# A change to a kernel

A Trainium2 kernel in raw Bass. Each change is traced through the code before it is run; then its result is given, and at the end why.

## The inputs

From the reference program:

~~~python
kernel_name = 'mk_adj_preln_d2_adj_r2_1d5219'
_drawn_inputs = setup_inputs
def setup_inputs(seed: int=0):
    np.random.seed(seed)
    _w = jnp.asarray
    def _rec_inputs():
        import jax
        import jax.numpy as jnp
        _gk = jax.random.key(seed)
        x = -0.0002928 + 1 * jax.random.normal(jax.random.fold_in(_gk, 1), (2048, 256), jnp.float32)
        _a = jax.random.bernoulli(jax.random.fold_in(_gk, 2), 0.0078125, (2048, 2048))
        _a = jnp.logical_or(_a, jnp.swapaxes(_a, -1, -2))
        _a = jnp.logical_or(_a, jnp.eye(2048, dtype=bool))
        _af = _a.astype(jnp.float32)
        _af = _af * jax.random.uniform(jax.random.fold_in(_gk, 3), (2048, 2048), jnp.float32, 0.05, 1000000000.0)
        adj = _af
        return (x, adj)
    x, adj = _rec_inputs()
    def _L0_gnn_setup():
        import jax, jax.numpy as jnp
        import numpy as np
        N_HEADS = 4
        N_HIDDEN = 256
        SLOPE = 0.01
        NEG = -1000000000.0
        key = jax.random.key(seed)
        k1, k2, k3, k4 = jax.random.split(key, 4)
        N, F_IN = (4096, 256)
        h = jax.random.normal(k1, (N, F_IN), dtype=jnp.float32)
        W = jax.random.normal(k2, (F_IN, N_HIDDEN * N_HEADS), dtype=jnp.float32) * 0.05
        a = jax.random.normal(k3, (N_HEADS, 2 * N_HIDDEN, 1), dtype=jnp.float32) * 0.05
        adj_mat = jnp.where(jax.random.uniform(k4, (N, N)) < 0.01, 0.0, NEG).astype(jnp.float32)
        return {'h': h, 'adj_mat': adj_mat, 'W': W, 'a': a}
    _L0_gnn_all = _L0_gnn_setup()
    _L0_gnn_in = {k: v for k, v in _L0_gnn_all.items() if k in ('W', 'a')}
    del _L0_gnn_all
    def _L1_gnn_setup():
        import jax, jax.numpy as jnp
        import numpy as np
        N = 4096
        F_IN = 256
        F_OUT = 256
        DENSITY = 0.01
        key = jax.random.key(seed)
        k_x, k_adj, k_w, k_b = jax.random.split(key, 4)
        input_features = jax.random.normal(k_x, (N, F_IN), dtype=jnp.float32)
        adj = (jax.random.uniform(k_adj, (N, N)) < DENSITY).astype(jnp.float32)
        idx = jnp.arange(N)
        adj = adj.at[idx, idx].set(1.0)
        W = jax.random.normal(k_w, (F_IN, F_OUT), dtype=jnp.float32) / np.sqrt(F_IN)
        b = jax.random.normal(k_b, (F_OUT,), dtype=jnp.float32) * 0.01
        return {'input_features': input_features, 'adj': adj, 'W': W, 'b': b}
    _L1_gnn_all = _L1_gnn_setup()
    _L1_gnn_in = {k: v for k, v in _L1_gnn_all.items() if k in ('W', 'b')}
    del _L1_gnn_all
    return {'x': x, 'adj': adj, 'L0_gnn_W': _L0_gnn_in['W'], 'L0_gnn_a': _L0_gnn_in['a'], 'L1_gnn_W': _L1_gnn_in['W'], 'L1_gnn_b': _L1_gnn_in['b']}
def setup_inputs(seed=0):
    import zlib
    import numpy as np
    out = dict(_drawn_inputs(seed))
    spreads = {}
    factors = {'L1_gnn_b': 6.897}
    for name, (base, spread) in spreads.items():
        noise = np.random.default_rng([zlib.crc32(name.encode()), seed]).standard_normal(out[name].shape)
        drawn = base * np.exp(spread * noise) if base else spread * noise
        out[name] = jnp.asarray(drawn.astype(out[name].dtype))
    for name, factor in factors.items():
        out[name] = (out[name] * factor).astype(out[name].dtype)
    return out
~~~

## The kernel

This version passes the check below. Parts that the changes do not touch are left out, as marked.

~~~python
from contextlib import ExitStack
import concourse.bass as bass
from concourse import mybir
P = 128
N = 2048
F = 256
HEADS = 4
NB = N // P
FK = F // P
UNITS = NB * HEADS
CH = NB // 2
BUFS = 4
BANK = 512
SLOPE = 0.01
EPS = 1e-5
P_SCALE = 2.0 ** 15
H_SCALE = 2.0 ** 11
W_SCALE = 2.0 ** 15
HT_SCALE = 2.0 ** -19
OUT_SCALE = 1.0 / (HEADS * P_SCALE * H_SCALE * W_SCALE * HT_SCALE)
def gnn_kernel(nc, x, adj, w0, a0, w1, b1, out):
# ... lines 22 to 24 left out
    bf16 = mybir.dt.bfloat16
    u16 = mybir.dt.uint16
# ... lines 27 to 36 stand in the diff
        return t.rearrange("(c p t) f -> p c t f", p=P, t=2)
    ctx = ExitStack()
    with ctx:
        where = {"": (nc.sbuf_base + 31) // 32 * 32}
        def size(shape, dt):
            n = 1
            for s in shape[1:]:
# ... lines 44 to 51 left out
        def alias(name, shape, dt, over, skip=0):
            return nc.alloc_sbuf_tensor_at(name, shape, dt, offset=where[over] + skip)
        D = place("dst_rows", [P, HEADS, N], fp32)
        AT = place("mask_t", [P, NB, CH, P, 2], u8)
        H = place("h_w_split", [P, HEADS, NB, 2 * F], fp16)
# ... lines 57 to 60 left out
        TA = place("probs_hi_t", [P, 2, NB, P], fp16)
        TB = place("probs_lo_t", [P, 2, NB, P], fp16)
# ... lines 63 to 66 left out
        DP = place("dst_pieces", [P, BANK], bf16)
        ident = place("ident", [P, P], fp32)
        src = place("src_bias", [P, UNITS], fp32)
        SEL = place("pick_rows", [P, HEADS], bf16)
# ... lines 71 to 77 left out
        out_scale = column(1)
# ... lines 79 to 81 left out
        late1, late2 = column(1), column(1)
        w_scale = column(1)
        MRL = alias("mask_rows_last", [P, N], u8, "adj_rows", 3 * N)
        def mask_slot(b):
            return AT[:, bass.ds(b, 1), :, :, :].rearrange("p b c i t -> p (b c i t)")
        HT1 = alias("h1_t", [P, FK, P], fp32, "x1_norm")
# ... lines 88 to 103 stand in the diff
        o += 4 * NB
        RS = alias("x_rstd", [P, NB], fp32, "x1_norm", o)
        o += 4 * NB
        MB = alias("x_bias", [P, NB], fp32, "x1_norm", o)
        o += 4 * NB
        WM = alias("w_max", [P, 8], fp32, "x1_norm", o)
        o += 4 * 8
        ST = alias("x_stats", [P, NB, 6], fp32, "x1")
        HIN = alias("hidden_in", [P, CH, 2, F], fp32, "adj_rows")
        HO = alias("hidden_split", [P, NB, 2 * F], f32r, "dst_rows")
        X1R = alias("x1_in", [P, CH, 2, F], fp32, "h_w_split")
        MC = alias("mask_columns", [P, BUFS, NB, P], f32r, "probs_hi")
        OH = alias("out_half", [P, BUFS, F], fp32, "h_w_split", 4 * NB * F)
        OX = alias("out_half_x1", [P, BUFS, F], fp32, "h_w_split", 4 * NB * F + 4 * BUFS * F)
        OUT = alias("out_rows", [P, 2, F], fp32, "h_w_split", 4 * NB * F + 8 * BUFS * F)
        deg = alias("deg", [P, NB], fp32, "h_w_split", 4 * NB * F + 10 * BUFS * F)
        rdeg = alias("rdeg", [P, NB], fp32, "h_w_split", 4 * NB * F + 10 * BUFS * F + 4 * NB)
# ... lines 121 to 132 stand in the diff
        x_in = [sem(f"x_in{g}") for g in range(4)]
        w0_in, a0_in, w1_in, b1_in = sem("w0_in"), sem("a0_in"), sem("w1_in"), sem("b1_in")
        adj_in, xres_in = [sem("adj_in0"), sem("adj_in1")], sem("xres_in")
# ... lines 136 to 157 stand in the diff
        probs_ready = sem("probs_ready")
        rsum_ready, rinv_ready = sem("rsum_ready"), sem("rinv_ready")
# ... lines 160 to 174 left out
        deg_ready, rdeg_ready, out_ready = sem("deg_ready"), sem("rdeg_ready"), sem("out_ready")
# ... lines 176 to 178 left out
        GROUPS = 2 * NB
# ... lines 180 to 183 left out
        def block_loop(eng, body, first=4, last=2):
            for ib in range(first):
                body(ib, ib % 2)
            with eng.Fori(first // 2, (NB - last) // 2) as pair:
                for parity in range(2):
                    body(2 * pair + parity, parity)
            for ib in range(NB - last, NB):
                body(ib, ib % 2)
        def final(ib):
            return isinstance(ib, int) and ib == NB - 1
        def logits_of(h, parity):
            return E[:, h, :] if h < HEADS - 1 else ADJ[:, parity, :]
# ... lines 196 to 206 stand in the diff
            def passed(b):
                if not isinstance(b, int):
# ... lines 209 to 224 left out
            def load_adj(ib, parity):
                if isinstance(ib, int) and ib == 1:
                    sp.wait_ge(pieces_ready, 1)
# ... lines 228 to 245 left out
            def transpose_mask(b):
# ... lines 247 to 251 left out
                last = isinstance(b, int) and b == NB - 1
                rows = MRL[:, :] if last else mask_slot(b + 1)
                sp.dma_start_transpose(mask_slot(b).bitcast(u16).rearrange("p (c i) -> p c i", c=CH),
                                       rows.bitcast(u16)).then_inc(mask_in, 16)
# ... lines 256 to 259 left out
            def slot(ib, h, parity):
# ... lines 261 to 271 left out
                if h == 1 and not (isinstance(ib, int) and ib + 2 >= NB):
# ... lines 273 to 277 left out
                    sp.wait_ge(mask_in, 16 * NB)
                    load_hidden(0)
# ... lines 280 to 298 stand in the diff
            transpose_hi(1, 1)
            transpose_lo(1, 1)
# ... lines 301 to 314 left out
            def store(c, t):
                sp.wait_ge(out_ready, 2 * c + t + 1)
                passed(c)
                rows = paired(out)[:, bass.ds(c, 1), t, :].rearrange("p b f -> p (b f)")
                sp.dma_start(rows, OUT[:, t, :]).then_inc(out_stored[t], 16)
# ... lines 320 to 325 left out
        def _(pool):
            nc.gpsimd.memset(ident[:, :], 0.0).then_inc(zeroed, 1)
            nc.gpsimd.memset(power[:, :], -0.5).then_inc(power_ready, 1)
# ... lines 329 to 335 stand in the diff
                pool.wait_ge(x_var_ready, g + 1)
                nc.gpsimd.tensor_scalar(VE[:, c], MV[:, c, 1], EPS, None, ALU.add).then_inc(x_veps_ready, 1)
                pool.wait_ge(x_veps_ready, g + 1)
                nc.gpsimd.tensor_tensor(RS[:, c], VE[:, c], power[:, :], ALU.pow).then_inc(x_rstd_ready, 1)
            def rstd_of(b):
                pool.wait_ge(mv_ready, b + 1)
                pool.sem_inc(passed_pool, 1)
                nc.gpsimd.tensor_scalar(veps[:, :], mv[:, 1:2], EPS, None, ALU.add).then_inc(veps_ready, 1)
# ... lines 344 to 349 left out
            def half_x1(c, t, j):
# ... lines 351 to 357 left out
                nc.gpsimd.tensor_tensor(OX[:, j, :], OH[:, j, :], res, ALU.add).then_inc(half_x1_ready, 1)
# ... lines 359 to 364 left out
            for j in range(BUFS):
                if j == 2:
                    pool.wait_ge(x1_in[1], 16)
# ... lines 368 to 436 stand in the diff
                act.wait_ge(logits_ready, u + 1)
                if past(u, HEADS):
                    act.wait_ge(rinv_ready, u - HEADS + 1)
                nc.scalar.activation(rows, rows, ACT.Exp, scale=-1.0,
                                     bias=nmax[:, h:h + 1], accum_out=rsum[:, h:h + 1]).then_inc(probs_ready, 1)
# ... lines 442 to 447 left out
            def h1_relu(b):
                act.wait_ge(h1_transposed, b + 1)
                nc.scalar.activation(HT1[:, :, :], PH.rearrange("p (k c) -> p k c", k=FK),
                                     ACT.Relu).then_inc(h1_ready, 1)
# ... lines 452 to 467 left out
            def cast(c, t, j):
# ... lines 469 to 479 left out
                for half in range(2):
                    rows = AT[:, bass.ds(2 * c + half, 1), :, t::2, :].rearrange("p b c m s -> p (b c) s m")
                    last = nc.scalar.activation(
                        MC[:, j, :, half * P // 2:(half + 1) * P // 2].rearrange("p (c s) m -> p c s m", s=2),
                        rows, ACT.Copy)
                last.then_inc(cast_ready, 1)
            def hidden_high(n):
                lo, hi = PARTS[n]
# ... lines 488 to 519 stand in the diff
                    slot(ib, h, parity)
            block_loop(act, body)
# ... lines 522 to 527 left out
            def out_half(q, j):
# ... lines 529 to 534 left out
                nc.scalar.activation(OH[:, j, :], AC[j][:, F:2 * F], ACT.Copy,
                                     scale=rdeg[:, bass.ds(q, 1)]).then_inc(out_half_ready, 1)
# ... lines 537 to 542 left out
                    cast(2 * quad + 2 + j // 2, j % 2, j)
            for j in range(BUFS):
# ... lines 545 to 558 stand in the diff
                    for k in range(FK):
                        c = (b * FK + k) * P
# ... lines 561 to 602 stand in the diff
            def seed(u, h):
                pe.wait_ge(relu_ready, u + 1)
                for c in range(4):
                    rows = slice(32 * c, 32 * c + 3 * HEADS)
                    last = nc.tensor.matmul(R[:, BANK * c:BANK * (c + 1)],
                                            SEL[rows, h:h + 1].to_broadcast([3 * HEADS, P]), DP[rows, :],
                                            start=False, stop=True, skip_group_check=True)
                last.then_inc(seeded, 1)
            def multiply(u, k, ib, h, parity):
# ... lines 612 to 615 left out
                for b in range(NB):
                    if b == NB // 2 and has(u + 4):
                        seed(u + 4, h)
                    last = nc.tensor.matmul(ACC[parity][:, :], TA[:, e, b, :], H[:, h, b, :],
                                            start=(h == 0 and b == 0), stop=False)
                last.then_inc(hi_multiplied, 1)
            def multiply_low(k, h, parity):
                e = h % 2
                pe.wait_ge(lo_in[e], 16 * (k + 1))
                for b in range(NB):
                    last = nc.tensor.matmul(ACC[parity][:, F:2 * F], TB[:, e, b, :], H[:, h, b, 0:F],
                                            start=False, stop=(h == HEADS - 1 and b == NB - 1))
                last.then_inc(unit_multiplied, 1)
            def transpose_h1(b):
# ... lines 630 to 632 left out
                for k in range(FK):
                    last = nc.tensor.transpose(PH[:, k * P:(k + 1) * P], HN1[:, k * P:(k + 1) * P], ident[:, :])
                last.then_inc(h1_transposed, 1)
            def hidden(b):
# ... lines 637 to 639 left out
                for k in range(FK):
                    last = nc.tensor.matmul(PG, HT1[:, k, :], W1[:, k, :],
                                            start=(k == 0), stop=(k == FK - 1))
                last.then_inc(hid_summed, 1)
            def slot(ib, h, parity):
# ... lines 645 to 648 left out
                    hidden(ib - 2)
# ... lines 650 to 666 stand in the diff
                for h in range(HEADS):
                    slot(ib, h, parity)
            block_loop(pe, body)
            def aggregate(q, j, lo=0, hi=NB):
# ... lines 671 to 674 left out
                for b in range(lo, hi):
                    last = nc.tensor.matmul(AC[j], MC[:, j, b, :], HO[:, b, :],
                                            start=(b == 0), stop=(b == NB - 1))
                if hi == NB:
                    last.then_inc(out_summed, 1)
# ... lines 680 to 698 left out
        def _(vec):
            chain = [0]
            def link(ins):
                chain[0] += 1
                ins.then_inc(vec_step, 1)
                vec.wait_ge(vec_step, chain[0])
            def x_bias(g):
                c = slice(4 * g, 4 * g + 4)
# ... lines 707 to 712 stand in the diff
                if last:
                    vec.wait_ge(probs_lo_ready, UNITS - 4)
                if not isinstance(ib, int):
# ... lines 716 to 780 stand in the diff
                if h == 0:
# ... lines 782 to 789 left out
                nc.vector.tensor_tensor_reduce(out=logits_of(h, parity), in0=R[:, :], in1=ADJ[:, parity, :],
                                               scale=-1.0, scalar=3.0e38, op0=ALU.add, op1=ALU.min,
                                               accum_out=nmax[:, h:h + 1]).then_inc(logits_ready, 1)
            def low(v, k, h, parity):
# ... lines 794 to 796 left out
                nc.vector.scalar_tensor_tensor(PB[:, h % 2, :], logits_of(h, parity), rinv[:, h:h + 1],
                                               PA[:, h % 2, :], ALU.mult, ALU.subtract).then_inc(probs_lo_ready, 1)
            def row_inverse(u, h):
                vec.wait_ge(probs_ready, u + 1)
                if past(u, HEADS):
                    vec.wait_ge(probs_lo_ready, u - HEADS + 1)
                nc.vector.tensor_scalar(rsum[:, h:h + 1], rsum[:, h:h + 1], 1.0 / P_SCALE, None,
                                        ALU.mult).then_inc(rsum_ready, 1)
                vec.wait_ge(rsum_ready, u + 1)
                if not isinstance(u, int):
                    vec.sem_inc(passed_vec, 1)
                nc.vector.reciprocal(rinv[:, h:h + 1], rsum[:, h:h + 1]).then_inc(rinv_ready, 1)
            def x1_sum(b, parity):
                vec.wait_ge(xres_in, 16 * (b + 1))
                vec.wait_ge(unit_multiplied, 4 * b + 4)
                nc.vector.scalar_tensor_tensor(X1[:, :], ACC[parity][:, F:2 * F], out_scale[:, :], X1[:, :],
                                               ALU.mult, ALU.add).then_inc(x1_half_ready, 1)
# ... lines 814 to 816 left out
                nc.vector.scalar_tensor_tensor(X1[:, :], ACC[parity][:, 0:F], out_scale[:, :], X1[:, :],
                                               ALU.mult, ALU.add).then_inc(x1_ready, 1)
# ... lines 819 to 831 left out
            def hidden(b):
                vec.wait_ge(hid_summed, b + 1)
                nc.vector.tensor_tensor(HID[:, :], PG, B1[:, :], ALU.add).then_inc(hid_ready, 1)
# ... lines 835 to 859 left out
            def degree(q):
                if isinstance(q, int) and q == 0:
                    vec.wait_ge(mask_in, 16 * NB)
                    vec.wait_ge(unit_multiplied, UNITS - 2)
                c, t = (q // 2, q % 2) if isinstance(q, int) else q
# ... lines 865 to 871 stand in the diff
                nc.vector.reciprocal(rdeg[:, bass.ds(at, 1)], deg[:, bass.ds(at, 1)]).then_inc(rdeg_ready, 1)
            def hidden_low(n):
                lo, hi = PARTS[n]
                vec.wait_ge(hid_hi_ready, n + 1)
# ... lines 876 to 905 stand in the diff
                    slot(ib, h, parity)
# ... lines 907 to 914 left out
            def finish(c, t, j):
# ... lines 916 to 922 left out
                nc.vector.scalar_tensor_tensor(OUT[:, t, :], AC[j][:, 0:F], rdeg[:, bass.ds(q, 1)], OX[:, j, :],
                                               ALU.mult, ALU.add).then_inc(out_ready, 1)
# ... lines 925 to 949 left out
~~~

## The check

Each version is built for the chip and then run in the instruction-level simulator with its race detector on. The run must end, and the outputs must be finite and agree with the reference within bounds. A version can fail by a data race, a semaphore race, a deadlock, NaN or inf, wrong values, a read of memory that it has not written, or a refusal by the build. The simulator fills memory that was never written with NaN and refuses most reads of bytes that still belong to an earlier tile.

## Change 1, to the kernel above

~~~diff
--- before.py
+++ after.py
@@ -27,10 +27,10 @@
     u8 = mybir.dt.uint8
     ALU = mybir.AluOpType
     ACT = mybir.ActivationFunctionType
-    AX = mybir.AxisListType
+    AX0 = mybir.AxisListType
     x1_dram = nc.dram_tensor("x1_scratch", (N, F), fp32, kind="Internal").ap()
     hid_dram = nc.dram_tensor("hidden_scratch", (N, F), fp32, kind="Internal").ap()
-    dst_dram = nc.dram_tensor("dst_scratch", (3, HEADS, N), fp32, kind="Internal").ap()
+    dst_dram = nc.dram_tensor("dst_scratch", (HEADS, N), fp32, kind="Internal").ap()
     def blocks(t):
         return t.rearrange("(b p) f -> p b f", p=P)
     def paired(t):
@@ -88,16 +88,18 @@
         HID = alias("hidden", [P, F], fp32, "x1_norm")
         XA = alias("x_all", [P, NB, F], fp32, "logits")
         WR = alias("w0_raw", [P, FK, HEADS * F], fp32, "dst_rows", 4 * 2 * N)
-        AB = alias("a_rows", [P, HEADS, 2 * F], fp32, "dst_rows", 4 * 3 * N)
+        WT = alias("w0_t", [P, HEADS, FK, FK, P], fp32, "dst_rows", 4 * 3 * N)
+        WAX = alias("wa_spread", [P, FK, 4, P], fp32, "dst_rows", 4 * N)
         HT = alias("h_t", [P, FK, N], fp32, "probs_hi")
-        JUNK = alias("junk", [P, FK * 2 * HEADS, F], fp32, "probs_hi_t")
-        SD = alias("src_dst_rows", [2 * HEADS, N], fp32, "probs_hi_t")
+        SD = alias("src_dst_rows", [P, BANK], fp32, "probs_hi_t")
         DS = alias("dst_split", [P, BANK], fp32, "adj_rows", 4 * N)
         WS = alias("w0_split", [P, 2, FK, HEADS * F], fp16, "mask_t", 4 * N)
         HS = alias("h_split", [P, 2, FK, N], fp16, "mask_t", 8 * N)
         o = 0
-        WA = alias("wa", [P, FK, 2, HEADS], fp32, "x1_norm", o)
-        o += 4 * FK * 2 * HEADS
+        AX = alias("a_columns", [P, 4, HEADS, FK], fp32, "x1_norm", o)
+        o += 4 * 4 * HEADS * FK
+        AR = alias("a_rows", [2 * HEADS * FK, P], fp32, "x1_norm", o)
+        o += 4 * P
         MV = alias("x_mean_var", [P, NB, 2], fp32, "x1_norm", o)
         o += 4 * NB * 2
         VE = alias("x_var_eps", [P, NB], fp32, "x1_norm", o)
@@ -121,12 +123,15 @@
         def psum(name, cols):
             return ctx.enter_context(nc.psum_tensor(name, [P, cols], fp32))
         R = psum("ps_relu", N)
-        ACC = [psum(f"ps_acc{i}", BANK) for i in range(2)]
-        PHB, PGB = psum("ps_h", BANK), psum("ps_g", BANK)
+        Q = psum("ps_q", N)
+        PW = [Q[:, BANK * j:BANK * (j + 1)] for j in range(4)]
+        ACC, PHB, PGB = PW[0:2], PW[2], PW[3]
         PH, PG = PHB[:, 0:F], PGB[:, 0:F]
-        PP = [R[:, 0:2 * BANK], R[:, 2 * BANK:4 * BANK]]
-        PS = [ACC[0], ACC[1], PHB, PGB]
-        PW = [ACC[1], PHB, PGB]
+        PP = [Q[:, 0:2 * BANK], Q[:, 2 * BANK:4 * BANK]]
+        AXP = PGB[:, 0:2 * HEADS * FK].rearrange("p (h s c) -> p h s c", h=HEADS, s=2)
+        MAXT, MAXB = R[0:1, 0:P], R[:, BANK:BANK + 2]
+        WAP = R[:, P:P + FK * 4 * HEADS].rearrange("p (k q h) -> p k q h", k=FK, q=4)
+        DSP, SRT = R[:, 2 * BANK:3 * BANK], R[:, 3 * BANK:4 * BANK]
         AC = [R[:, BANK * j:BANK * (j + 1)] for j in range(BUFS)]
         def sem(name):
             return ctx.enter_context(nc.semaphore(name))
@@ -136,22 +141,23 @@
         x1_stored, hid_stored = sem("x1_stored"), sem("hid_stored")
         hid_in = [sem(f"hid_in{n}") for n in range(4)]
         x1_in, out_stored = [sem("x1_in0"), sem("x1_in1")], [sem("out_stored0"), sem("out_stored1")]
-        dst_stored, dst_in = sem("dst_stored"), [None] + [sem(f"dst_in{h}") for h in range(1, HEADS)]
-        pieces_in = sem("pieces_in")
+        dst_stored, dst_in = sem("dst_stored"), [sem(f"dst_in{h}") for h in range(HEADS)]
         zeroed, ident_ready, power_ready = sem("zeroed"), sem("ident_ready"), sem("power_ready")
         vec_step = sem("vec_step")
         x_veps_ready = sem("x_veps_ready")
         x_var_ready, x_rstd_ready, x_bias_ready = sem("x_var_ready"), sem("x_rstd_ready"), sem("x_bias_ready")
-        h_ready, h_hi_ready, h_lo_ready = sem("h_ready"), sem("h_hi_ready"), sem("h_lo_ready")
+        h_ready = [sem(f"h_ready{g}") for g in range(4)]
+        h_hi_ready, h_lo_ready = sem("h_hi_ready"), sem("h_lo_ready")
         h_transposed, ht_ready = sem("h_transposed"), sem("ht_ready")
-        wa_ready = sem("wa_ready")
+        a_turned, a_ready, w_turned, wt_ready = sem("a_turned"), sem("a_ready"), sem("w_turned"), sem("wt_ready")
+        wa_summed, wa_zeroed, wa_ready = sem("wa_summed"), sem("wa_zeroed"), sem("wa_ready")
         w_max_ready, w_max_turned, w_max_found, w_max_spread = (
             sem("w_max_ready"), sem("w_max_turned"), sem("w_max_found"), sem("w_max_spread"))
         w_scale_ready, w_hi_ready, w_lo_ready = sem("w_scale_ready"), sem("w_hi_ready"), sem("w_lo_ready")
         sd_summed, sd_ready = sem("sd_summed"), sem("sd_ready")
-        dst0_spread, dst0_ready = sem("dst0_spread"), sem("dst0_ready")
+        dst0_spread = sem("dst0_spread")
         src_transposed, src_ready = sem("src_transposed"), sem("src_ready")
-        split_zeroed, pieces_ready = sem("split_zeroed"), sem("pieces_ready")
+        pieces_ready = sem("pieces_ready")
         hw_summed, hw_hi_ready, hw_lo_ready = sem("hw_summed"), sem("hw_hi_ready"), sem("hw_lo_ready")
         relu_ready, seeded = sem("relu_ready"), sem("seeded")
         logits_ready = sem("logits_ready")
@@ -196,11 +202,13 @@
         block = ctx.enter_context(nc.Block())
         @block.sync
         def _(sp):
-            for g in range(4):
+            def load_x(g):
                 sp.dma_start(XA[:, 4 * g:4 * g + 4, :], blocks(x)[:, 4 * g:4 * g + 4, :]).then_inc(x_in[g], 16)
+            load_x(0)
+            load_x(1)
             sp.dma_start(WR[:, :, :], w0.rearrange("(k p) d -> p k d", p=P)).then_inc(w0_in, 16)
-            sp.dma_start(AB[:, :, :].rearrange("p h d -> p (h d)"),
-                         a0.rearrange("h d o -> (h d o)").partition_broadcast(P)).then_inc(a0_in, 16)
+            load_x(2)
+            load_x(3)
             sp.dma_start(ADJ[:, 0, :], adj[0:P, :]).then_inc(adj_in[0], 16)
             sp.dma_start(W1[:, :, :], w1.rearrange("(k p) f -> p k f", p=P)).then_inc(w1_in, 16)
             sp.dma_start(B1[:, :], b1.partition_broadcast(P)).then_inc(b1_in, 16)
@@ -280,19 +288,19 @@
                 if final(ib) and h == 2:
                     sp.wait_ge(probs_lo_ready, UNITS)
                     load_hidden(1)
+            sp.wait_ge(sd_ready, 1)
+            for c in range(4):
+                sp.dma_start(dst_dram[:, BANK * c:BANK * (c + 1)], SD[32 * c:32 * c + HEADS, :])\
+                    .then_inc(dst_stored, 16)
+            sp.wait_ge(dst_stored, 64)
+            def load_dst(h):
+                sp.dma_start(D[:, h, :], dst_dram[h, :].partition_broadcast(P)).then_inc(dst_in[h], 16)
+            load_dst(1)
+            sp.wait_ge(w_lo_ready, 2)
+            load_dst(2)
+            load_dst(3)
+            load_dst(0)
             transpose_mask(0)
-            sp.wait_ge(sd_ready, 4)
-            for q in range(3):
-                sp.dma_start(dst_dram[q, :, :], SD[HEADS:2 * HEADS, :]).then_inc(dst_stored, 16)
-            sp.wait_ge(dst_stored, 48)
-            sp.wait_ge(split_zeroed, 1)
-            for c in range(4):
-                sp.dma_start(DS[32 * c:32 * c + 3 * HEADS, :],
-                             dst_dram.rearrange("q h n -> (q h) n")[:, BANK * c:BANK * (c + 1)])\
-                    .then_inc(pieces_in, 16)
-            sp.wait_ge(w_lo_ready, 1)
-            for h in range(1, HEADS):
-                sp.dma_start(D[:, h, :], dst_dram[0, h, :].partition_broadcast(P)).then_inc(dst_in[h], 16)
             load_adj(1, 1)
             transpose_hi(0, 0)
             transpose_lo(0, 0)
@@ -329,7 +337,7 @@
             pool.wait_ge(zeroed, 1)
             nc.gpsimd.affine_select(out=ident[:, :], in_=ident[:, :], compare_op=ALU.not_equal, fill=1.0,
                                     base=0, pattern=[[-1, P]], channel_multiplier=1).then_inc(ident_ready, 1)
-            nc.gpsimd.memset(DS[:, :], 0.0).then_inc(split_zeroed, 1)
+            nc.gpsimd.memset(WAX[:, :, :, :], 0.0).then_inc(wa_zeroed, 1)
             pool.wait_ge(power_ready, 1)
             for g in range(4):
                 c = slice(4 * g, 4 * g + 4)
@@ -368,69 +376,77 @@
                 half_x1(CH - 2 + j // 2, j % 2, j)
         @block.scalar
         def _(act):
+            nc.scalar.dma_start(AR[:, :], a0.rearrange("h d o -> (h d o)").rearrange("(r d) -> r d", d=P))\
+                .then_inc(a0_in, 16)
+            def a_columns():
+                act.wait_ge(a_turned, 1)
+                for q in range(4):
+                    last = nc.scalar.activation(AX[:, q, :, :], AXP[:, :, 0 if q == 3 else 1, :], ACT.Copy)
+                last.then_inc(a_ready, 1)
             def h_relu(g):
-                act.wait_ge(x_bias_ready, g + 1)
+                act.wait_ge(x_bias_ready, 1)
                 for b in range(4 * g, 4 * g + 4):
                     last = nc.scalar.activation(XA[:, b, :], XA[:, b, :], ACT.Relu, scale=RS[:, b:b + 1],
                                                 bias=MB[:, b:b + 1])
-                last.then_inc(h_ready, 1)
+                last.then_inc(h_ready[g], 1)
+            def w_columns(half):
+                act.wait_ge(w_turned, half + 1)
+                nc.scalar.activation(WT[:, 2 * half:2 * half + 2, :, :, :].rearrange("p h k d c -> p (h k d c)"),
+                                     R[:, 2 * BANK * half:2 * BANK * (half + 1)], ACT.Copy).then_inc(wt_ready, 1)
             def h_columns(g):
                 act.wait_ge(h_transposed, g + 1)
                 nc.scalar.activation(
                     HT[:, :, 4 * g * P:(4 * g + 4) * P].rearrange("p k (b c) -> p b k c", b=4),
                     PP[g % 2].rearrange("p (b k c) -> p b k c", b=4, k=FK),
-                    ACT.Copy).then_inc(ht_ready, 1)
+                    ACT.Relu).then_inc(ht_ready, 1)
             def h_high(g):
                 c = slice(4 * g * P, (4 * g + 4) * P)
                 act.wait_ge(ht_ready, g + 1)
                 nc.scalar.activation(HS[:, 0, :, c], HT[:, :, c], ACT.Copy, scale=H_SCALE).then_inc(h_hi_ready, 1)
-            h_relu(0)
+            def w_high(pair):
+                c = slice(2 * F * pair, 2 * F * (pair + 1))
+                act.wait_ge(w_scale_ready, 1)
+                nc.scalar.activation(WS[:, 0, :, c], WR[:, :, c], ACT.Copy, scale=w_scale[:, :]).then_inc(w_hi_ready, 1)
+            a_columns()
             h_relu(1)
+            w_columns(0)
+            w_columns(1)
             h_columns(0)
-            h_relu(2)
             h_columns(1)
-            h_relu(3)
+            w_high(0)
+            h_high(0)
             h_columns(2)
             h_columns(3)
-            def dst0_rows(g):
-                act.wait_ge(dst0_spread, g + 1)
-                nc.scalar.activation(D[:, 0, BANK * g:BANK * (g + 1)], R[:, BANK * g:BANK * (g + 1)], ACT.Copy)\
-                    .then_inc(dst0_ready, 1)
-            def w_high():
-                act.wait_ge(w_scale_ready, 1)
-                nc.scalar.activation(WS[:, 0, :, :], WR[:, :, :], ACT.Copy, scale=w_scale[:, :]).then_inc(w_hi_ready, 1)
-            h_high(0)
-            w_high()
-            for g in range(4):
-                act.wait_ge(sd_summed, g + 1)
-                nc.scalar.activation(SD[:, BANK * g:BANK * (g + 1)], PS[g][0:2 * HEADS, :], ACT.Copy, scale=SLOPE)\
-                    .then_inc(sd_ready, 1)
-                if g >= 1:
-                    h_high(g)
-            for g in range(4):
-                dst0_rows(g)
+            h_high(1)
+            act.wait_ge(sd_summed, 1)
+            nc.scalar.activation(SD[:, :], DSP, ACT.Copy).then_inc(sd_ready, 1)
+            h_high(2)
             act.wait_ge(src_transposed, 1)
             nc.scalar.activation(
-                src[:, :].rearrange("p (b h) -> p b h", h=HEADS),
-                ACC[0][:, 0:NB * 2 * HEADS].rearrange("p (b s h) -> p b s h", s=2, h=HEADS)[:, :, 0, :],
+                src[:, :].rearrange("p (c q h) -> p c q h", c=4, h=HEADS),
+                SRT.rearrange("p (q c r) -> p c q r", q=4, c=4)[:, :, :, 3 * HEADS:4 * HEADS],
                 ACT.Copy, scale=(1.0 - SLOPE) / SLOPE).then_inc(src_ready, 1)
+            h_high(3)
+            w_high(1)
             def hw_high(g):
                 pair, b = g // NB, g % NB
                 act.wait_ge(hw_summed, g + 1)
                 nc.scalar.activation(H[:, 2 * pair:2 * pair + 2, b, 0:F],
-                                     PW[g % 3][:, :].rearrange("p (h f) -> p h f", h=2),
+                                     PW[g % 4][:, :].rearrange("p (h f) -> p h f", h=2),
                                      ACT.Copy, scale=HT_SCALE).then_inc(hw_hi_ready, 1)
             def relu_term(u, h):
+                rows = D[:, h, :]
                 if isinstance(u, int) and u == 0:
                     act.wait_ge(src_ready, 1)
-                    act.wait_ge(dst0_ready, 4)
+                    act.wait_ge(dst0_spread, 1)
+                    rows = R[:, :]
                 else:
                     act.wait_ge(logits_ready, u)
-                if isinstance(u, int) and 1 <= u < HEADS:
-                    act.wait_ge(dst_in[u], 16)
+                if isinstance(u, int) and 1 <= u <= HEADS:
+                    act.wait_ge(dst_in[h], 16)
                 if not isinstance(u, int):
                     act.sem_inc(passed_act, 1)
-                nc.scalar.activation(R[:, :], D[:, h, :], ACT.Relu, scale=(1.0 - SLOPE) / SLOPE,
+                nc.scalar.activation(R[:, :], rows, ACT.Relu, scale=(1.0 - SLOPE) / SLOPE,
                                      bias=src[:, bass.ds(u, 1)]).then_inc(relu_ready, 1)
             def exp(u, h, parity):
                 rows = logits_of(h, parity)
@@ -488,32 +504,34 @@
                 act.wait_ge(hid_in[n], 16)
                 nc.scalar.activation(HO[:, 2 * lo:2 * hi, 0:F], HIN[:, lo:hi, :, :].rearrange("p c t f -> p (c t) f"),
                                      ACT.Copy).then_inc(hid_hi_ready, 1)
-            for g in range(4):
+            for g in range(3):
                 hw_high(g)
             relu_term(0, 0)
-            for g in range(4, 10):
+            for g in range(3, 8):
                 hw_high(g)
             relu_term(1, 1)
-            hw_high(10)
+            hw_high(8)
             exp(0, 0, 0)
-            for g in range(11, 14):
+            for g in range(9, 13):
                 hw_high(g)
             relu_term(2, 2)
+            hw_high(13)
+            exp(1, 1, 0)
             hw_high(14)
-            exp(1, 1, 0)
             high(0, 0, 0, 0)
             for g in range(15, 18):
                 hw_high(g)
             relu_term(3, 3)
             hw_high(18)
             exp(2, 2, 0)
+            hw_high(19)
             high(1, 0, 1, 0)
-            for g in range(19, 22):
+            for g in range(20, 23):
                 hw_high(g)
             relu_term(4, 0)
-            hw_high(22)
+            hw_high(23)
             exp(3, 3, 0)
-            for g in range(23, GROUPS):
+            for g in range(24, GROUPS):
                 hw_high(g)
             def body(ib, parity):
                 for h in range(HEADS):
@@ -545,14 +563,11 @@
                 out_half(NB - BUFS + j, j)
         @block.tensor
         def _(pe):
-            def keep_warm(n, moving, stationary):
+            def keep_warm(n):
                 for _ in range(n):
-                    nc.tensor.matmul(ACC[0][:, 0:moving.shape[-1]], stationary, moving, start=True, stop=True)
-            pe.wait_ge(ident_ready, 1)
-            pe.wait_ge(x_in[1], 16)
-            keep_warm(16, ident[:, :], ident[:, :])
-            for g in range(4):
-                pe.wait_ge(h_ready, g + 1)
+                    nc.tensor.matmul(SRT[:, 0:P], ident[:, :], ident[:, :], start=True, stop=True)
+            def turn_h(g):
+                pe.wait_ge(h_ready[g], 1)
                 if g >= 2:
                     pe.wait_ge(ht_ready, g - 1)
                 for b in range(4):
@@ -561,42 +576,80 @@
                         last = nc.tensor.transpose(PP[g % 2][:, c:c + P], XA[:, 4 * g + b, k * P:(k + 1) * P],
                                                    ident[:, :])
                 last.then_inc(h_transposed, 1)
-                if g < 3:
-                    keep_warm(6, ident[:, :], ident[:, :])
-            def spread_dst0(g):
-                pe.wait_ge(sd_ready, g + 1)
-                pick0 = ident[0:2 * HEADS, HEADS:HEADS + 1].to_broadcast([2 * HEADS, P])
-                nc.tensor.matmul(R[:, BANK * g:BANK * (g + 1)], pick0, SD[:, BANK * g:BANK * (g + 1)],
-                                 start=True, stop=True).then_inc(dst0_spread, 1)
+            def scores(c):
+                pe.wait_ge(ht_ready, c + 1)
+                for k in range(FK):
+                    last = nc.tensor.matmul(DSP, WAX[:, k, c, :], HT[:, k, BANK * c:BANK * (c + 1)],
+                                            start=(c == 0 and k == 0), stop=(c == 3 and k == FK - 1))
+                if c == 3:
+                    last.then_inc(sd_summed, 1)
+            pe.wait_ge(ident_ready, 1)
+            keep_warm(12)
+            pe.wait_ge(a0_in, 16)
+            nc.tensor.transpose(PGB[:, 0:2 * HEADS * FK], AR[:, :], ident[0:2 * HEADS * FK, 0:2 * HEADS * FK]).then_inc(a_turned, 1)
+            turn_h(0)
+            pe.wait_ge(w0_in, 16)
+            for half in range(2):
+                for h in range(2 * half, 2 * half + 2):
+                    for k in range(FK):
+                        for d in range(FK):
+                            c = h * BANK + (k * FK + d) * P
+                            f = h * F + d * P
+                            last = nc.tensor.transpose(R[:, c:c + P], WR[:, k, f:f + P], ident[:, :])
+                last.then_inc(w_turned, 1)
+            pe.wait_ge(a_ready, 1)
+            turn_h(1)
+            pe.wait_ge(wt_ready, 1)
             pe.wait_ge(w_max_ready, 1)
-            nc.tensor.transpose(PGB[0:1, 0:P], WM[:, 0:1], ident[:, :]).then_inc(w_max_turned, 1)
+            nc.tensor.transpose(MAXT, WM[:, 0:1], ident[:, :]).then_inc(w_max_turned, 1)
+            pe.wait_ge(wt_ready, 2)
+            for h in range(HEADS):
+                for k in range(FK):
+                    for d in range(FK):
+                        last = nc.tensor.matmul(WAP[:, k, :, h], WT[:, h, k, d, :], AX[:, :, h, d],
+                                                start=(d == 0), stop=(d == FK - 1))
+            last.then_inc(wa_summed, 1)
             pe.wait_ge(w_max_found, 1)
-            nc.tensor.matmul(PHB[:, 0:2], ident[0:1, 0:1].to_broadcast([1, P]), WM[0:1, 2:4],
+            nc.tensor.matmul(MAXB, ident[0:1, 0:1].to_broadcast([1, P]), WM[0:1, 2:4],
                              start=True, stop=True).then_inc(w_max_spread, 1)
+            keep_warm(6)
+            turn_h(2)
             pe.wait_ge(wa_ready, 1)
-            pe.wait_ge(w_scale_ready, 1)
-            for g in range(4):
-                pe.wait_ge(ht_ready, g + 1)
-                for k in range(FK):
-                    last = nc.tensor.matmul(PS[g][0:2 * HEADS, :], WA[:, k, :, :], HT[:, k, BANK * g:BANK * (g + 1)],
-                                            start=(k == 0), stop=(k == FK - 1))
-                last.then_inc(sd_summed, 1)
-                if g >= 1:
-                    spread_dst0(g - 1)
-            spread_dst0(3)
-            for b in range(NB):
-                last = nc.tensor.transpose(ACC[0][:, b * 2 * HEADS:(b + 1) * 2 * HEADS], SD[:, b * P:(b + 1) * P],
-                                           ident[0:2 * HEADS, 0:2 * HEADS])
-            last.then_inc(src_transposed, 1)
+            scores(0)
+            scores(1)
+            turn_h(3)
+            scores(2)
+            scores(3)
+            def src_columns():
+                pe.wait_ge(sd_ready, 1)
+                for q in range(4):
+                    last = nc.tensor.transpose(SRT[:, P * q:P * (q + 1)], SD[:, P * q:P * (q + 1)], ident[:, :])
+                last.then_inc(src_transposed, 1)
+            def spread_dst0():
+                pe.wait_ge(pieces_ready, 1)
+                pe.wait_ge(src_ready, 1)
+                for c in range(4):
+                    rows = slice(32 * c, 32 * c + 3 * HEADS)
+                    last = nc.tensor.matmul(R[:, BANK * c:BANK * (c + 1)],
+                                            SEL[rows, 0:1].to_broadcast([3 * HEADS, P]), DP[rows, :],
+                                            start=True, stop=True)
+                last.then_inc(dst0_spread, 1)
             def weigh(g):
                 pair, b = g // NB, g % NB
                 c = slice(2 * F * pair, 2 * F * (pair + 1))
-                if g >= 3:
-                    pe.wait_ge(hw_lo_ready, g - 2)
+                if g == 0:
+                    pe.wait_ge(ht_ready, 4)
+                if pair == 0 and b % 4 == 0:
+                    pe.wait_ge(h_hi_ready, b // 4 + 1)
+                    pe.wait_ge(h_lo_ready, b // 4 + 1)
+                if b == 0:
+                    pe.wait_ge(w_lo_ready, pair + 1)
+                if g >= 4:
+                    pe.wait_ge(hw_lo_ready, g - 3)
                 i = 0
                 for left, right in ((0, 0), (0, 1), (1, 0)):
                     for k in range(FK):
-                        last = nc.tensor.matmul(PW[g % 3][:, :], HS[:, left, k, b * P:(b + 1) * P], WS[:, right, k, c],
+                        last = nc.tensor.matmul(PW[g % 4][:, :], HS[:, left, k, b * P:(b + 1) * P], WS[:, right, k, c],
                                                 start=(i == 0), stop=(i == 5))
                         i += 1
                 last.then_inc(hw_summed, 1)
@@ -650,17 +703,14 @@
                 multiply_low(k, h, parity)
                 if h == 3 and past(ib, 1):
                     transpose_h1(ib - 1)
-            pe.wait_ge(w_lo_ready, 1)
-            pe.wait_ge(h_hi_ready, 4)
-            pe.wait_ge(h_lo_ready, 4)
-            pe.wait_ge(sd_ready, 4)
-            pe.wait_ge(src_ready, 1)
             for g in range(GROUPS):
                 weigh(g)
-                if g == 7:
-                    pe.wait_ge(pieces_ready, 1)
-                if 7 <= g <= 19 and g % 4 == 3:
-                    seed((g - 7) // 4, (g - 7) // 4 % 4)
+                if g == 0:
+                    src_columns()
+                if g == 2:
+                    spread_dst0()
+                if g % 5 == 0 and 1 <= g // 5 <= 4:
+                    seed(g // 5 - 1, g // 5 - 1)
             pe.wait_ge(hw_lo_ready, GROUPS)
             pe.wait_ge(w1_in, 16)
             def body(ib, parity):
@@ -707,6 +757,21 @@
                 vec.wait_ge(x_rstd_ready, g + 1)
                 nc.vector.scalar_tensor_tensor(MB[:, c], MV[:, c, 0], -1.0, RS[:, c], ALU.mult, ALU.mult)\
                     .then_inc(x_bias_ready, 1)
+            def x_stats(g):
+                vec.wait_ge(x_in[g], 16)
+                for b in range(4 * g, 4 * g + 4):
+                    last = nc.vector.bn_stats(ST[:, b, :], XA[:, b, :])
+                link(last)
+                for b in range(4 * g, 4 * g + 4):
+                    last = nc.vector.bn_aggr(MV[:, b, :], ST[:, b, :])
+                last.then_inc(x_var_ready, 1)
+            def x_norm(g):
+                vec.wait_ge(x_rstd_ready, g + 1)
+                vec.wait_ge(x_var_ready, g + 1)
+                for b in range(4 * g, 4 * g + 4):
+                    last = nc.vector.tensor_scalar(XA[:, b, :], XA[:, b, :], MV[:, b, 0:1], RS[:, b:b + 1],
+                                                   ALU.subtract, ALU.mult)
+                last.then_inc(h_ready[g], 1)
             def mask_rows(ib, parity):
                 vec.wait_ge(adj_in[parity], 8 * (ib - parity) + 16)
                 last = isinstance(ib, int) and ib == NB - 1
@@ -716,65 +781,65 @@
                     vec.sem_inc(passed_vec, 1)
                 rows = MRL[:, :] if last else mask_slot(ib + 1)
                 nc.vector.tensor_scalar(rows, ADJ[:, parity, :], 0.0, None, ALU.not_equal).then_inc(mask_rows_ready, 1)
-            for g in range(4):
-                vec.wait_ge(x_in[g], 16)
-                for b in range(4 * g, 4 * g + 4):
-                    last = nc.vector.bn_stats(ST[:, b, :], XA[:, b, :])
-                link(last)
-                for b in range(4 * g, 4 * g + 4):
-                    last = nc.vector.bn_aggr(MV[:, b, :], ST[:, b, :])
-                last.then_inc(x_var_ready, 1)
-                if g >= 1:
-                    x_bias(g - 1)
-            x_bias(3)
-            vec.wait_ge(w0_in, 16)
-            nc.vector.tensor_reduce(WM[:, 0:1], WR[:, :, :], AX.XY, ALU.max, apply_absolute_value=True)\
-                .then_inc(w_max_ready, 1)
-            vec.wait_ge(a0_in, 16)
-            for k in range(FK):
-                for s in range(2):
-                    for h in range(HEADS):
-                        last = nc.vector.tensor_tensor_reduce(
-                            out=JUNK[:, (k * 2 + s) * HEADS + h, :], in0=WR[:, k, h * F:(h + 1) * F],
-                            in1=AB[:, h, s * F:(s + 1) * F], scale=1.0,
-                            scalar=0.0, op0=ALU.mult, op1=ALU.add, accum_out=WA[:, k, s, h:h + 1])
-                if k == 0:
-                    vec.wait_ge(w_max_turned, 1)
-                    link(nc.vector.tensor_reduce(WM[0:1, 4:5], PGB[0:1, 0:P], AX.X, ALU.max))
-                    link(nc.vector.tensor_scalar(WM[0:1, 2:3], WM[0:1, 4:5], 1e-30, None, ALU.max))
-                    nc.vector.reciprocal(WM[0:1, 3:4], WM[0:1, 2:3]).then_inc(w_max_found, 1)
-            last.then_inc(wa_ready, 1)
-            vec.wait_ge(w_max_spread, 1)
-            nc.vector.tensor_scalar(out_scale[:, :], PHB[:, 0:1], OUT_SCALE, None, ALU.mult)
-            nc.vector.tensor_scalar(w_scale[:, :], PHB[:, 1:2], W_SCALE, None, ALU.mult).then_inc(w_scale_ready, 1)
-            mask_rows(0, 0)
             vec.wait_ge(ident_ready, 1)
             quarter = ident[:, :].rearrange("p (c r) -> p c r", c=4)
             sel = ident[:, :].rearrange("p (c h) -> p h c", h=HEADS)
-            link(nc.vector.tensor_reduce(WM[:, 4:8], sel, AX.X, ALU.add))
+            link(nc.vector.tensor_reduce(WM[:, 4:8], sel, AX0.X, ALU.add))
             nc.vector.tensor_scalar(SEL[:, :], WM[:, 4:8], 1.0, None, ALU.mult)
-            nc.vector.tensor_reduce(late1[:, :], quarter[:, :, HEADS:3 * HEADS], AX.XY, ALU.add, negate=True)
-            link(nc.vector.tensor_reduce(late2[:, :], quarter[:, :, 2 * HEADS:3 * HEADS], AX.XY, ALU.add, negate=True))
-            vec.wait_ge(w_hi_ready, 1)
-            nc.vector.scalar_tensor_tensor(WS[:, 1, :, :], WR[:, :, :], w_scale[:, :], WS[:, 0, :, :],
-                                           ALU.mult, ALU.subtract).then_inc(w_lo_ready, 1)
-            for g in range(4):
+            nc.vector.tensor_reduce(late1[:, :], quarter[:, :, HEADS:3 * HEADS], AX0.XY, ALU.add, negate=True)
+            link(nc.vector.tensor_reduce(late2[:, :], quarter[:, :, 2 * HEADS:3 * HEADS], AX0.XY, ALU.add, negate=True))
+            def w_low(pair):
+                c = slice(2 * F * pair, 2 * F * (pair + 1))
+                vec.wait_ge(w_hi_ready, pair + 1)
+                nc.vector.scalar_tensor_tensor(WS[:, 1, :, c], WR[:, :, c], w_scale[:, :], WS[:, 0, :, c],
+                                               ALU.mult, ALU.subtract).then_inc(w_lo_ready, 1)
+            def h_low(g):
                 c = slice(4 * g * P, (4 * g + 4) * P)
                 vec.wait_ge(h_hi_ready, g + 1)
                 nc.vector.scalar_tensor_tensor(HS[:, 1, :, c], HT[:, :, c], H_SCALE, HS[:, 0, :, c],
                                                ALU.mult, ALU.subtract).then_inc(h_lo_ready, 1)
+            def pieces():
+                vec.wait_ge(sd_summed, 1)
+                rest = DSP
+                for late in (late1, late2):
+                    link(nc.vector.tensor_scalar(DP[:, :], rest, 1.0, None, ALU.mult))
+                    link(nc.vector.scalar_tensor_tensor(DS[:, :], DP[:, :], late[:, :], rest, ALU.mult, ALU.add))
+                    rest = DS[:, :]
+                nc.vector.tensor_scalar(DP[:, :], rest, 1.0, None, ALU.mult).then_inc(pieces_ready, 1)
+            x_stats(0)
+            x_stats(1)
+            x_norm(0)
+            x_bias(1)
+            vec.wait_ge(w0_in, 16)
+            nc.vector.tensor_reduce(WM[:, 0:1], WR[:, :, :], AX0.XY, ALU.max, apply_absolute_value=True)\
+                .then_inc(w_max_ready, 1)
+            x_stats(2)
+            vec.wait_ge(w_max_turned, 1)
+            link(nc.vector.tensor_reduce(WM[0:1, 4:5], MAXT, AX0.X, ALU.max))
+            link(nc.vector.tensor_scalar(WM[0:1, 2:3], WM[0:1, 4:5], 1e-30, None, ALU.max))
+            nc.vector.reciprocal(WM[0:1, 3:4], WM[0:1, 2:3]).then_inc(w_max_found, 1)
+            x_stats(3)
+            x_norm(2)
+            vec.wait_ge(w_max_spread, 1)
+            nc.vector.tensor_scalar(out_scale[:, :], MAXB[:, 0:1], OUT_SCALE, None, ALU.mult)
+            nc.vector.tensor_scalar(w_scale[:, :], MAXB[:, 1:2], W_SCALE, None, ALU.mult).then_inc(w_scale_ready, 1)
+            vec.wait_ge(wa_zeroed, 1)
+            vec.wait_ge(wa_summed, 1)
+            for c in range(4):
+                last = nc.vector.tensor_scalar(WAX[:, :, c, 32 * c:32 * c + 4 * HEADS],
+                                               WAP.rearrange("p k q h -> p k (q h)"), SLOPE, None, ALU.mult)
+            last.then_inc(wa_ready, 1)
+            x_norm(3)
+            w_low(0)
+            h_low(0)
+            h_low(1)
+            pieces()
             vec.wait_ge(b1_in, 16)
-            def pieces():
-                vec.wait_ge(pieces_in, 64)
-                for late in (late1, late2):
-                    link(nc.vector.tensor_scalar(DP[:, :], DS[:, :], 1.0, None, ALU.mult))
-                    link(nc.vector.scalar_tensor_tensor(DS[:, :], DP[:, :], late[:, :], DS[:, :], ALU.mult, ALU.add))
-                nc.vector.tensor_scalar(DP[:, :], DS[:, :], 1.0, None, ALU.mult).then_inc(pieces_ready, 1)
             def hw_low(g):
                 pair, b = g // NB, g % NB
                 vec.wait_ge(hw_hi_ready, g + 1)
                 nc.vector.scalar_tensor_tensor(H[:, 2 * pair:2 * pair + 2, b, F:2 * F],
-                                               PW[g % 3][:, :].rearrange("p (h f) -> p h f", h=2), HT_SCALE,
+                                               PW[g % 4][:, :].rearrange("p (h f) -> p h f", h=2), HT_SCALE,
                                                H[:, 2 * pair:2 * pair + 2, b, 0:F],
                                                ALU.mult, ALU.subtract).then_inc(hw_lo_ready, 1)
             def logits(u, ib, h, parity):
@@ -865,7 +930,7 @@
                 at = 2 * c + t
                 nc.vector.tensor_reduce(deg[:, bass.ds(at, 1)],
                                         AT[:, :, bass.ds(c, 1), :, t].rearrange("p b c i -> p (b c) i"),
-                                        AX.XY, ALU.add).then_inc(deg_ready, 1)
+                                        AX0.XY, ALU.add).then_inc(deg_ready, 1)
                 vec.wait_ge(deg_ready, at + 1)
                 if not isinstance(at, int):
                     vec.sem_inc(passed_vec, 1)
@@ -876,30 +941,36 @@
                 nc.vector.tensor_tensor(HO[:, 2 * lo:2 * hi, F:2 * F],
                                         HIN[:, lo:hi, :, :].rearrange("p c t f -> p (c t) f"),
                                         HO[:, 2 * lo:2 * hi, 0:F], ALU.subtract).then_inc(hid_lo_ready, 1)
-            for g in range(4):
-                hw_low(g)
-            pieces()
-            for g in range(4, 8):
-                hw_low(g)
+            hw_low(0)
+            h_low(2)
+            hw_low(1)
+            h_low(3)
+            hw_low(2)
+            w_low(1)
+            hw_low(3)
+            mask_rows(0, 0)
+            hw_low(4)
             logits(0, 0, 0, 0)
-            for g in range(8, 12):
+            for g in range(5, 10):
                 hw_low(g)
             logits(1, 0, 1, 0)
-            hw_low(12)
+            hw_low(10)
             row_inverse(0, 0)
-            for g in range(13, 16):
+            for g in range(11, 15):
                 hw_low(g)
             logits(2, 0, 2, 0)
+            hw_low(15)
+            row_inverse(1, 1)
             hw_low(16)
             low(0, 0, 0, 0)
-            row_inverse(1, 1)
             for g in range(17, 20):
                 hw_low(g)
             logits(3, 0, 3, 0)
             hw_low(20)
+            row_inverse(2, 2)
+            hw_low(21)
             low(1, 0, 1, 0)
-            row_inverse(2, 2)
-            for g in range(21, GROUPS):
+            for g in range(22, GROUPS):
                 hw_low(g)
             def body(ib, parity):
                 for h in range(HEADS):
~~~

### Trace

1. The diff, hunk by hunk.
 - Names: `AX` becomes `AX0`; `dst_dram` shrinks to (HEADS, N).
 - Aliases: `WT`, `WAX` in dst_rows; `SD` [128,512]; `AX`, `AR` in x1_norm; `AB`, `JUNK`, `WA` go.
 - PSUM: `Q` (4 banks) replaces ACC/PHB/PGB; `PP` moves from R to Q; `AXP` sits in PGB; `MAXT`, `WAP`, `MAXB`, `DSP`, `SRT` sit in R.
 - Semaphores: `h_ready[4]`, `a_*`, `w_turned`, `wt_ready`, `wa_summed`, `wa_zeroed`, `dst_in[0]` are added; `pieces_in`, `split_zeroed`, `dst0_ready` go.
 - SP: loads reordered, dst stores by quarter, `load_dst` order 1,2,3,0.
 - Pool: `memset(WAX)`.
 - ACT, PE, DVE: prologue rebuilt, `PW` rotates over 4, interleaving changed.

2. SBUF aliases. dst_rows is 4·2048·4 = 32768 bytes. WAX is 4096 bytes at 8192 (D row 1), WR 8192 at 16384 (row 2), WT 8192 at 24576 (row 3). Can a `load_dst` overwrite live bytes? Row 1 follows `sp.wait_ge(dst_stored, 64)`, after `sd_ready`, after `sd_summed`, so every score matmul has read WAX. Rows 2 and 3 follow `sp.wait_ge(w_lo_ready, 2)`, after the last WR reader; WT's readers precede `wa_summed`. Closed. In x1_norm the new offsets sum to 128+512+128+64+64+64+32 = 992 bytes, within the 1024 bytes that `HT1` already takes there.

3. The a and W columns. AR row r = h·4+s·2+c, and its transpose gives `AXP` (h s c). q=0..2 take s=1 (dst), q=3 takes s=0 (src). R column h·512+(k·2+d)·128 matches WT's (h k d c). `WAP[:, k, :, h]` sums d=0,1 with consecutive start/stop. `turn_h(1)` writes Q banks 2 and 3 over AXP only after `pe.wait_ge(a_ready, 1)`. Values and order are sound.

4. Scores. WAX quarter c is nonzero only in columns 32c..32c+15, the memset is awaited by `wa_zeroed`, and one group accumulates c=0..3, k=0..1 in R bank 2. Row 32c+4q+h holds dst for q<3. `late1` is −1 on rows 4..11 and `late2` on rows 8..11, so `pieces` forms three bf16 pieces; `spread_dst0` sums them with `start=True`, which also leaves R's written bits set for `seed`. DS occupies ADJ parity 1, and `load_adj` waits `pieces_ready`. No gap.

5. Source columns. The output is `src ... "p (c q h) -> p c q h"`, while the input is `SRT` split as q, c, r. Token block is 4c+q. Paired dimension by dimension, src block 4·i+j receives SRT (q=i, c=j), which is block 4j+i. Does that reach the output? `adj` entries go up to 1e9 and are added to the logits; about 33 edges per row leave gaps near 3e7, so softmax is one-hot and a logit shift of order one vanishes (fp32 spacing near 1e9 is 64). The permutation is therefore a defect in the code that these inputs would hardly show.

6. Deadlock search. DVE: stats 0, stats 1, norm 0, bias 1, max, stats 2, MAXT reduction, stats 3, norm 2, scale, WAX, norm 3, `w_low(0)`. PE reaches MAXT after `turn_h(1)`, which needs `h_ready[1]` from ACT's `h_relu(1)`, after `x_bias(1)`; no return edge. `x_bias_ready` is raised once and awaited at 1. `turn_h(2)` needs norm 2, placed before the WAX wait. Later, `weigh(4)` needs `hw_lo_ready` 1; `seed(0)` at g=5 needs relu 0, after hw_high(2); logits(0) follows hw_low(4). Middle: seed(1) at g=10 needs relu 1, after hw_high(7). Last: seed(3) at g=20 needs relu 3, after hw_high(17), and `weigh(20)` needs 17 low parts, which DVE gives before logits(3). No cycle.

7. Q reuse. `weigh(0)` writes Q bank 0 after `ht_ready` 4, so PP has been drained. `weigh(g)` waits `hw_lo_ready` g−3, which matches the rotation of 4. HT under PA is read last by `h_low(3)`, before logits(0), which precedes `high(0)`. Closed. `spread_dst0` overwrites all R banks after `pieces_ready` and `src_ready`, covering both DSP readers and SRT's.

8. R bank 0. `MAXT = R[0:1, 0:P]` and `WAP` = R columns 128..159 share bank 0 (columns 0..511) and, for partition 0, quadrant 0. PE issues `nc.tensor.transpose(MAXT, ...)...(w_max_turned, 1)`, then `pe.wait_ge(wt_ready, 2)`, then 16 WAP matmuls. DVE waits `w_max_turned` 1 and reads `MAXT`. Does anything hold the WAP matmuls until that read ends? `wt_ready` comes from ACT's `w_columns(1)`, which waits only `w_turned` 2. The one PE wait tied to the read, `pe.wait_ge(w_max_found, 1)`, stands after the WAP matmuls. So a PE write and a DVE read of one bank and quadrant are unordered. The Trainium skill's PSUM page says such a pair collides even at disjoint columns and must be guarded by bank × quadrant. In the removed code the max row lay in PGB and PE's next wait was `w_max_found`.

9. R bank 2. ACT's `activation(SD, DSP, Copy)` and DVE's `pieces` both wait only `sd_summed` 1 and both read bank 2 on all quadrants. ACT has `h_high(1)` in front and DVE `h_low(1)`, which itself waits h_high(1); nothing orders the two reads. The same PSUM page counts ScalarE-read with VectorE-read as a collision.

10. Other shared banks. MAXB is in bank 1; WAP's read by DVE follows `wa_summed` with PE then in bank 1 or Q. SRT is in bank 3 while DVE may still read bank 2. `keep_warm(6)` writes bank 3 after `wt_ready` 2. All separate.

11. Weighing. The unordered PE write against the DVE read in R bank 0 is met first, with the two DSP reads behind it. Both touch disjoint bytes or only read, so whether they are reported depends on the check working by bank. The src permutation ranks below, masked by the adjacency scale. The forecast is a PSUM bank conflict, with passing a serious alternative.

Verdict before the run: it fails with a data race (chance of passing: 45 in 100).

### Result

The version failed with a data race.

~~~text
PsumBankConflict: PSUM bank conflict (core 0): DVE READ(ps_relu) and the earlier PE WRITE(ps_relu) both use PSUM bank 0, partitions 0-31, and nothing orders them: the earlier instruction is PE instruction #56 and engine DVE is only synchronized with PE instructions through #46.
Prior Instruction I-1495 :  PE Matmult out=[dt.float32@ps_relu_set+130:[[2048, 128], [4, 4]]] in=[dt.float32@a_columns_79_set+5:[[32, 128], [8, 4]], dt.float32@w0_t_72_set+1152:[[2048, 128], [1, 128]]] start_tensor_calc=False stop_tensor_calc=True tile_size=(128, 128) tile_position=(0, 0) 
Current Instruction I-3374 : DVE TensorReduce wait:S[w_max_turned]>=1 out=[dt.float32@w_max_85_set+4:[[8, 1], [1, 1]]] in=[dt.float32@ps_relu_set:[[2048, 1], [1, 128]]] op=AluOpType.max axis=AxisListType.X  update:S[vec_step]++1
~~~

## Trying a fix

Step 8 found it: PE #56 is a `WAP` matmul, and the DVE reduction reads `MAXT` in bank 0 knowing PE only through #46. The wait on `w_max_found` must precede those matmuls. Step 9's two `DSP` readers repeat the slip in bank 2, so `pieces` must wait for `sd_ready`.

~~~diff
--- before.py
+++ after.py
@@ -604,4 +604,5 @@
             nc.tensor.transpose(MAXT, WM[:, 0:1], ident[:, :]).then_inc(w_max_turned, 1)
             pe.wait_ge(wt_ready, 2)
+            pe.wait_ge(w_max_found, 1)
             for h in range(HEADS):
                 for k in range(FK):
@@ -610,5 +611,4 @@
                                                 start=(d == 0), stop=(d == FK - 1))
             last.then_inc(wa_summed, 1)
-            pe.wait_ge(w_max_found, 1)
             nc.tensor.matmul(MAXB, ident[0:1, 0:1].to_broadcast([1, P]), WM[0:1, 2:4],
                              start=True, stop=True).then_inc(w_max_spread, 1)
@@ -800,5 +800,5 @@
                                                ALU.mult, ALU.subtract).then_inc(h_lo_ready, 1)
             def pieces():
-                vec.wait_ge(sd_summed, 1)
+                vec.wait_ge(sd_ready, 1)
                 rest = DSP
                 for late in (late1, late2):
~~~

`w_max_found` follows the linked `MAXT` read, and DVE reaches it without the `WAP` sums, so the earlier wait closes no cycle. ACT raises `sd_ready` without needing `pieces`, so DVE can wait for it too, and it carries `sd_summed` along. No count or space changes. The remaining risk is a further conflict that the first one hid, perhaps through an alias in left-out lines, which weighs moderately. Chance of passing: 84 in 100.

The patched version passed the check.

The pass confirms that `w_max_found` ahead of the `WAP` matmuls orders bank 0: a cure, which gives up running those matmuls beside DVE's max reduction. The wait also spans the clamp and reciprocal; moving `WAP` to a bank that no other engine uses until DVE has read it would keep the overlap. The `sd_ready` wait gives up the two concurrent reads of `DSP`; the rule on shared banks asks for it, but no run tested it alone. The patched version was not run on a chip.

## Why change 1 failed

The deciding rule, from the Trainium skill's PSUM page and restated by the message, is that two engines must not use one bank and quadrant unordered, even at disjoint columns. Before the change the max row lay in PGB, and PE's next wait was the one on DVE's result. That page measures mostly wrong read data and an error status for such a pair, so a run on the chip would be expected to go wrong whenever the two overlap in time.

The trace in hindsight. The forecast was right. Step 8 decided it.

Step 5 is false: "the input is `SRT` split as q, c, r" omits `-> p c q r`. Dimensions pair c with c and q with q, so block 4c+q lands at 4c+q, and "a defect in the code" does not exist. Step 11 repeats it as "The src permutation".

Step 10's "PE then in bank 1 or Q" leaves out bank 3, where `keep_warm(6)` writes; bank 0, which DVE reads, is still untouched there.

The result settles that the check works by bank and quadrant. Step 9's pair of `DSP` reads was not reached in the failing run. The patched version orders it, so whether the check would have reported it stays open.

To carry over. When PSUM results are repacked into shared banks, list for each bank and quadrant every engine's accesses, and check that a wait orders any two of them that come from different engines, two reads included, even at other columns.
